# A change to a kernel

A Trainium2 kernel in raw Bass. Each change is traced through the code before it is run; then its result is given, and at the end why.

## The inputs

The reference program's inputs, by name, type and shape:

~~~text
x: float32 [32, 64, 1024]
itok_B_0_15: int32 [32]
condB_coeff: float32 [32]
mask_Bx4096x4096_ik1: int32 [32, 1024, 1024]
L0_cond_weights: float32 [16, 64, 64]
L0_cond2_W: float32 [1024, 1024]
L0_cond2_b: float32 [1024]
L0_ffn_w_int: int8 [1024, 1024]
L0_ffn_w_scale: float32 []
L0_ffn_bias: float32 [1024]
~~~

## The kernel

This version passes the check below. Parts that the changes do not touch are left out, as marked.

~~~python
from contextlib import ExitStack
import numpy as np
import concourse.bass as bass
from concourse import mybir
F32 = mybir.dt.float32
F32R = mybir.dt.float32r
BF16 = mybir.dt.bfloat16
I32 = mybir.dt.int32
I8 = mybir.dt.int8
U32 = mybir.dt.uint32
ALU = mybir.AluOpType
ACT = mybir.ActivationFunctionType
AX = mybir.AxisListType
P = 128
B, C, L = 32, 64, 1024
PAIRS = B * C // P
LAST = PAIRS - 1
HALF = L // 2
KC = L // P
QT = L // 4
TAU = QT + 2
TOPK = 6
NCOND = 16
MAGIC = 12582912.0
STEPS = 2 * KC
CHUNKS = PAIRS * STEPS
R = 12
LEAD = 2
X1_KEPT = PAIRS - 2
W1_CHUNK = CHUNKS - 12
W1_SLOT = W1_CHUNK % R
GAP = 104.0
KEEP = 0.8
DVE_STEPS = (1, 3, 4, 12, 13, 15)
def screen_tables():
    t = np.arange(QT) + 0.5
    k = 2 * np.arange(QT) + 1
    w = 2 * np.pi / L
    fwd = np.cos(w * np.outer(t, k)).reshape(2, P, QT).transpose(1, 0, 2).reshape(P, 2 * QT)
    inv = np.zeros((P, 2, TAU))
    inv[:, :, :QT + 1] = (2 / L * np.cos(w * np.outer(k, np.arange(QT + 1)))).reshape(2, P, QT + 1).transpose(1, 0, 2)
    return (np.ascontiguousarray(fwd, dtype=np.float32), inv.reshape(P, 2 * TAU).astype(np.float32),
            np.eye(P, dtype=np.float32))
def wait(eng, sem, value):
    if value > 0:
        eng.wait_ge(sem, value)
def by_dve(t):
    return (t - LEAD) % STEPS in DVE_STEPS
def dve_signs(t):
    return sum(by_dve(u) for u in range(t + 1))
def act_signs(t):
    return sum(not by_dve(u) for u in range(t + 1))
def rows_of(b):
    return slice(C * b, C * b + C)
def adaln_attn_ffn(nc, x_in, itok, coeff, mask, cond_w, w2t, b2, wqt, w_scale, bias, t_fwd, t_inv, t_eye, out):
    x_rows = x_in.rearrange("(n a) c t -> n (a c) t", a=2)
    out_rows = out.rearrange("(n a) c t -> n (a c) t", a=2)
    mask_units = mask.rearrange("b (u p k) o -> (b u) p k o", k=2, p=P)
    x1_dram = nc.dram_tensor("x1_scratch", (X1_KEPT, P, L), F32, kind="Internal").ap()
    with ExitStack() as ctx:
        place = {}
        def sb(name, shape, dt):
            place[name] = -(-nc.sbuf_base // 32) * 32
            return ctx.enter_context(nc.sbuf_tensor(name, shape, dt))
        def over(earlier, name, shape, dt, skip=0):
            return nc.alloc_sbuf_tensor_at(name, shape, dt, offset=place[earlier] + skip)
        def ps(name, shape):
            return ctx.enter_context(nc.psum_tensor(name, shape, F32))
        def sem(name):
            return ctx.enter_context(nc.semaphore(name))
        w_hi, w_lo = sb("w_hi", [P, KC, L], F32R), sb("w_lo", [P, KC, L], F32R)
        w_raw = over("w_lo", "w_raw", [P, KC, L], F32)
        h2t = sb("h2t", [P, PAIRS, KC, P], F32)
        ring = sb("ring", [P, R, L], F32R)
        ring_i = over("ring", "ring_i", [P, R, L], I32)
        xs = [sb(f"xs{q}", [P, KC, 4, C], F32R) for q in range(2)]
        xw = sb("xw", [P, KC, P], F32R)
# ... lines 78 to 80 left out
        eye = sb("eye", [P, P], F32)
        cond = [sb(f"cond{q}", [P, P], F32) for q in range(2)]
        coef = sb("coef", [P, B], F32)
# ... lines 84 to 98 left out
        prob = sb("prob", [P, 8], F32)
        lag = sb("lag", [P, 8], U32)
        part_sum = sb("part_sum", [P, 2], F32)
        bit_u = over("odd", "bit_u", [P, 10, 8], U32)
        bit, bit_not = (over("odd", name, [P, 10, 8], F32, at) for name, at in (("bit", 320), ("bit_not", 640)))
        spare = [over(f"xs{q}", f"spare{q}", [P, 2, L], F32) for q in range(2)]
        amax_cols = sb("amax_cols", [P, PAIRS + 1], F32)
        wsc, magic = sb("wsc", [P, 1], F32), sb("magic", [P, 1], F32)
        amax, amax_all, zero, rest, quot, xsc, inv_scale, both32 = (
            over("odd", name, [P, 1], F32, 32 * i) for i, name in enumerate(
                ["amax", "amax_all", "zero", "rest", "quot", "xsc", "inv_scale", "both32"]))
        both = over("odd", "both", [P, 1], BF16, 32 * 8)
        fwd_in = over("h2t", "fwd_in", [P, 2 * QT], F32, 15 * 4 * L)
        inv_in = over("h2t", "inv_in", [P, 2 * TAU], F32, 14 * 4 * L)
        x_pair2 = over("h2t", "x_pair2", [P, L], F32, 13 * 4 * L)
        warm = over("h2t", "warm", [P, HALF], BF16, 12 * 4 * L)
        w_words = [over("y", "w_words0", [P, KC // 2, L // 4], I32),
                   over("ring", "w_words1", [P, KC // 2, L // 4], I32, W1_SLOT * 4 * L)]
        w_bf_a = over("xs0", "w_bf_a", [P, KC // 2, L], BF16)
        w_bf_b = over("ring", "w_bf_b", [P, KC // 2, L], BF16, 6 * 4 * L)
        rnd = over("ring", "rnd", [P, 2, L], F32, 8 * 4 * L)
        q8 = over("ring", "q8", [P, 2, KC, P], BF16)
        acc = over("ring", "acc", [P, 2, L], BF16, 4 * L)
        scaled = over("ring", "scaled", [P, 2, L], BF16, 2 * 4 * L)
        back = over("w_hi", "back", [P, PAIRS, L], F32)
        dif = [ps(f"dif{q}", [P, 2, HALF]) for q in range(2)]
        lin = ps("lin", [P, 2, HALF])
        ab = ps("ab", [P, 2, HALF])
        prod = [dif[0], dif[1], lin, ab]
        def quarters(bank):
            return ab[:, bank, :].rearrange("p (k r) -> p k r", k=4)
        def w_bf(k):
            return w_bf_a[:, k, :] if k < KC // 2 else w_bf_b[:, k - KC // 2, :]
        def w_i8(k):
            return w_words[k // (KC // 2)][:].bitcast(I8)[:, k % (KC // 2), :]
        def x_of(pair):
            return x_pair2 if pair == 2 else x[pair % 2]
        def h2_of(pair):
            return h2t[:, pair].rearrange("p k r -> p (k r)")
        def x1_of(pair):
            return x[pair - X1_KEPT][:] if pair >= X1_KEPT else back[:, pair, :]
        tok_in, fwd_land, inv_land, eye_in, const_in, bias_in = map(
            sem, ["tok_in", "fwd_land", "inv_land", "eye_in", "const_in", "bias_in"])
# ... lines 142 to 146 left out
        wq_in, scale_in = [sem("wq_in0"), sem("wq_in1")], sem("scale_in")
        x1_back = [sem(f"x1_back{i}") for i in range(X1_KEPT)]
        stored = [sem(f"stored{i}") for i in range(4)]
        y_mm, dt_mm, f_mm, corr_mm, flag_mm, xt_mm, ht_mm = map(
            sem, ["y_mm", "dt_mm", "f_mm", "corr_mm", "flag_mm", "xt_mm", "ht_mm"])
        sign_used, lin_first, lin_mm = map(sem, ["sign_used", "lin_first", "lin_mm"])
        mm_done, last_mm = sem("mm_done"), sem("last_mm")
        y_sb, dt_sb, sq_sb, exp_sb, xt_hi_sb, xw_sb, act_sign, dif_sb, w_hi_sb = map(
            sem, ["y_sb", "dt_sb", "sq_sb", "exp_sb", "xt_hi_sb", "xw_sb", "act_sign", "dif_sb", "w_hi_sb"])
        last_part_sb, wq_act, first_rnd, rnd_sb, acc_sb, last_acc = map(
            sem, ["last_part_sb", "wq_act", "first_rnd", "rnd_sb", "acc_sb", "last_acc"])
        y_half = sem("y_half")
        warm_sb, odd_sb, fold_sb, other_sb, gap_sb, clear_sb, flag_sb, top_sb, x1_sb, xb_sb, general = map(
            sem, ["warm_sb", "odd_sb", "fold_sb", "other_sb", "gap_sb", "clear_sb", "flag_sb", "top_sb", "x1_sb",
                  "xb_sb", "general"])
        xt_lo_sb, dve_sign, s_sb, h2_sb, ht_sb, amax_sb, w_lo_sb = map(
            sem, ["xt_lo_sb", "dve_sign", "s_sb", "h2_sb", "ht_sb", "amax_sb", "w_lo_sb"])
        last_sum_sb, last_h2_sb, wq_dve, amax_row_sb, sc_sb, scales = map(
            sem, ["last_sum_sb", "last_h2_sb", "wq_dve", "amax_row_sb", "sc_sb", "scales"])
        first_low, first_q, low_sb, q_sb, scaled_sb, res_sb, last_scaled, last_res = map(
            sem, ["first_low", "first_q", "low_sb", "q_sb", "scaled_sb", "res_sb", "last_scaled", "last_res"])
        pool_const, table_sb, amax_all_sb = map(sem, ["pool_const", "table_sb", "amax_all_sb"])
        block = ctx.enter_context(nc.Block())
        @block.sync
        def _(sp):
            def load_mask(u):
                wait(sp, sign_used, 2 * u + 2 - R)
                i = 2 * u % R
                sp.dma_start(ring_i[:, i:i + 2, :], mask_units[u]).then_inc(mask_in[u % (R // 2)], 16)
            def load_cond(pair, b):
                v = sp.value_load(tok[0:1, 2 * pair + b:2 * pair + b + 1], min_val=0, max_val=NCOND - 1)
                if b == 0:
                    wait(sp, y_mm, pair - 1)
                sp.dma_start(cond[pair % 2][rows_of(b), rows_of(b)], cond_w[v]).then_inc(cond_in[pair % 2], 16)
            def load_w(k):
                sp.dma_start(w_raw[:, k, :], w2t[:, k, :]).then_inc(w_in[k], 16)
            sp.dma_start(tok[:], itok.rearrange("(a n) -> a n", a=1)).then_inc(tok_in, 16)
            load_mask(0)
            sp.wait_ge(tok_in, 16)
            sp.wait_ge(pool_const, 2)
            for pair in range(2):
                load_cond(pair, 0)
# ... lines 189 to 197 left out
            load_w(3)
            sp.dma_start(bias_row[:], bias.rearrange("(a n) -> a n", a=1).broadcast_to([P, L])).then_inc(bias_in, 16)
            load_w(4)
            load_mask(4)
# ... lines 202 to 204 left out
            load_w(7)
            sp.dma_start(wsc[:], w_scale.rearrange("(a n) -> a n", a=1).broadcast_to([P, 1])).then_inc(scale_in, 16)
            for p in range(PAIRS):
                n, m = p + 1, p + 2
                for s in range(STEPS):
# ... lines 210 to 216 left out
                    if s == 11 and p == PAIRS - 2:
                        sp.wait_ge(x1_sb, PAIRS)
                        sp.dma_start(w_words[0][:], wqt[:, 0:KC // 2, :]).then_inc(wq_in[0], 16)
                    if s == 5 and p == LAST:
                        sp.wait_ge(sign_used, W1_CHUNK + 1)
                        sp.dma_start(w_words[1][:], wqt[:, KC // 2:KC, :]).then_inc(wq_in[1], 16)
            sp.wait_ge(lin_mm, PAIRS)
            sp.wait_ge(x1_stored[0], 16 * (X1_KEPT // 2))
            sp.wait_ge(x1_stored[1], 16 * (X1_KEPT // 2))
            for pair in range(X1_KEPT):
                sp.dma_start(back[:, pair, :], x1_dram[pair]).then_inc(x1_back[pair], 16)
            for pair in range(PAIRS - 1):
                sp.wait_ge(res_sb, pair + 1)
                sp.dma_start(out_rows[pair], x1_of(pair)).then_inc(stored[pair % 4], 16)
            for i in range(2):
                cols = slice(i * HALF, (i + 1) * HALF)
                sp.wait_ge(last_res, i + 1)
                sp.dma_start(out_rows[LAST][:, cols], x1_of(LAST)[:, cols]).then_inc(stored[3], 16)
            for i in range(4):
                sp.wait_ge(stored[i], 16 * (PAIRS // 4 + (i == 3)))
        @block.tensor
        def _(pe):
            def keep_warm(count, dst, data):
                for _ in range(count):
                    pe.matmul(dst, data[:, 0:P], data, start=True, stop=True)
            def cond_y(m, dst=ab):
                pe.wait_ge(x_in_s[m % 2], 16 * (m // 2 + 1))
                pe.wait_ge(cond_in[m % 2], 32 * (m // 2 + 1))
                if m > 1:
                    pe.wait_ge(xt_hi_sb, 2 * m)
                    pe.wait_ge(xt_lo_sb, 2 * m)
                for i in range(2):
                    mm = pe.matmul(dst[:, i, :], cond[m % 2][:], x_of(m)[:, i * HALF:(i + 1) * HALF], start=True, stop=True)
                mm.then_inc(y_mm, 1)
# ... lines 251 to 263 left out
            def odd_correlation(n):
                pe.wait_ge(sq_sb, n + 1)
                for j in range(2):
                    mm = pe.matmul(ab[:, 0, 0:TAU], power_t[:, j, :], inv[:, j, :], start=(j == 0), stop=(j == 1))
                mm.then_inc(corr_mm, 1)
            def count_clear(n):
                pe.wait_ge(clear_sb, n + 1)
                pe.matmul(ab[0:1, 0, 0:1], clear[:], ones[:], start=True, stop=True).then_inc(flag_mm, 1)
            def transpose_x1(n):
                pe.wait_ge(x1_sb, n + 1)
                if n > 0:
                    wait(pe, ht_sb, 2 * (n - 1))
                for half in range(2):
                    for c in range(4):
                        k = 4 * half + c
                        mm = pe.transpose(quarters(half)[:, c, :], x_of(n)[:, 2 * P * (k // 2) + k % 2:2 * P * (k // 2 + 1):2], eye[:])
                    mm.then_inc(xt_mm, 1)
# ... lines 281 to 286 left out
            def difference(p, s):
# ... lines 288 to 299 left out
                for i in range(2):
                    mm = pe.matmul(dif[par][:, i, :], lhs, ring[:, t % R, i * HALF:(i + 1) * HALF],
                                   start=(c == 0), stop=(c == KC - 1))
                mm.then_inc(sign_used, 1)
            def linear(p, h):
                k, i = h // 2, h % 2
                if h == 0:
                    wait(pe, h2_sb, p)
                if h % 8 == 0:
                    pe.wait_ge(xw_sb, 2 * p + h // 8 + 1)
                if p == 0 and i == 0:
                    pe.wait_ge(w_hi_sb, k + 1)
                    pe.wait_ge(w_lo_sb, k + 1)
                if h == 0 and p == 0:
                    pe.wait_ge(y_sb, 2)
                lo = xs[p % 2][:, k, 1:3, :].rearrange("p a r -> p (a r)")
                cols = slice(i * HALF, (i + 1) * HALF)
                pe.matmul(lin[:, i, :], xw[:, k, :], w_hi[:, k, cols], start=(k == 0), stop=False)
                pe.matmul(lin[:, i, :], xw[:, k, :], w_lo[:, k, cols], start=False, stop=False)
                mm = pe.matmul(lin[:, i, :], lo, w_hi[:, k, cols], start=False, stop=(k == KC - 1))
                if h == 7:
                    mm.then_inc(lin_first, 1)
                if h == 15:
                    mm.then_inc(lin_mm, 1)
            def halves_at(p, s):
                if p == LAST:
                    return {4: [0], 5: [1, 2], 6: [3], 7: [4, 5], 8: [6], 9: [7, 8], 10: [9], 11: [10, 11], 12: [12],
                            13: [13, 14], 14: [15]}.get(s, [])
                if p == LAST - 1:
                    return {5: [0, 1], 6: [2], 7: [3, 4], 8: [5], 9: [6, 7], 10: [8], 11: [9, 10], 12: [11],
                            13: [12, 13], 14: [14], 15: [15]}.get(s, [])
                return [s - 5] if s >= 5 else []
            def linear_at(p, s):
                if s < 4 and 0 < p < LAST:
                    for h in ([11], [12], [13], [14, 15])[s]:
                        linear(p - 1, h)
                for h in halves_at(p, s):
                    linear(p, h)
            pe.wait_ge(warm_sb, 1)
            keep_warm(16, dif[1][:, 0, :], warm[:])
            cond_y(0)
            keep_warm(8, dif[1][:, 0, :], warm[:])
            pe.wait_ge(table_sb, 2)
            fold_transposed(0)
            keep_warm(3, dif[1][:, 0, :], warm[:])
            pe.wait_ge(table_sb, 3)
            spectrum(0)
            keep_warm(3, dif[1][:, 0, :], warm[:])
            pe.wait_ge(table_sb, 4)
            odd_correlation(0)
            keep_warm(4, dif[1][:, 0, :], warm[:])
# ... lines 351 to 355 left out
            for p in range(PAIRS):
                o, n, m = p - 1, p + 1, p + 2
                for s in range(STEPS):
# ... lines 359 to 372 left out
                    if s == 8 and o >= 0:
                        pe.wait_ge(ht_sb, 2 * o + 1)
                        transpose_h2(o, 1, 1)
                    if s == 11 and n < PAIRS:
                        transpose_x1(n)
                    if s == 14 and m < PAIRS:
                        cond_y(m)
            table = inv[:].rearrange("p a t -> p (a t)")[:, 0:HALF]
            pe.wait_ge(s_sb, B - 1)
            keep_warm(12, dif[0][:, 0, :], table)
            pe.wait_ge(ht_sb, 2 * LAST)
            for half in range(2):
                pe.wait_ge(last_h2_sb, half + 1)
                for c in range(4):
                    k = 4 * half + c
                    mm = pe.transpose(quarters(half)[:, c, :], h2t[:, LAST, k, :], eye[:])
                mm.then_inc(ht_mm, 1)
            keep_warm(32, dif[0][:, 0, :], table)
            pe.wait_ge(wq_dve, 5)
            pe.wait_ge(wq_act, 3)
            for pair in range(PAIRS):
                dst, b = prod[pair % 4], pair % 2
                if pair == 0:
                    for k in range(KC):
                        pe.wait_ge(q_sb if k >= KC // 2 else first_q, 1)
                        for i in range(2):
                            mm = pe.matmul(dst[:, i, :], q8[:, b, k, :], w_bf(k)[:, i * HALF:(i + 1) * HALF],
                                           start=(k == 0), stop=(k == KC - 1))
                    mm.then_inc(mm_done, 1)
                    continue
                pe.wait_ge(q_sb, pair + 1)
                wait(pe, acc_sb, pair - 3)
                for i in range(2):
                    for k in range(KC):
                        mm = pe.matmul(dst[:, i, :], q8[:, b, k, :], w_bf(k)[:, i * HALF:(i + 1) * HALF],
                                       start=(k == 0), stop=(k == KC - 1))
                    if pair == LAST:
                        mm.then_inc(last_mm, 1)
                if pair < LAST:
                    mm.then_inc(mm_done, 1)
        @block.scalar
        def _(act):
            def evac_y(m, src=ab):
                act.wait_ge(y_mm, m + 1)
                wait(act, x1_sb, m)
                nc.scalar.activation(y[:].rearrange("p (n c) -> p n c", n=2), src[:], ACT.Copy).then_inc(y_sb, 1)
            def evac_folded(n):
                act.wait_ge(dt_mm, n + 1)
                wait(act, f_mm, n)
                nc.scalar.activation(folded_t[:], quarters(0)[:, 0:2, :], ACT.Copy).then_inc(dt_sb, 1)
            def squares(n):
                act.wait_ge(f_mm, n + 1)
                wait(act, corr_mm, n)
                nc.scalar.activation(power_t[:], quarters(1)[:, 0:2, :], ACT.Square).then_inc(sq_sb, 1)
            def exponentials(n):
                act.wait_ge(top_sb, n + 1)
                nc.scalar.activation(expo[:, 0:TOPK], top[:, 0:TOPK], ACT.Exp, bias=neg_top[:, 0:1],
                                     accum_out=exp_sum[:, 0:1]).then_inc(exp_sb, 1)
# ... lines 431 to 437 left out
            def side_by_side(p, half):
                if half == 0:
                    wait(act, lin_first, p)
                else:
                    wait(act, lin_mm, p)
                ks = slice(4 * half, 4 * half + 4)
                act.wait_ge(xt_hi_sb, 2 * p + half + 1)
                nc.scalar.activation(xw[:, ks, :].rearrange("p k (a r) -> p k a r", a=2), xs[p % 2][:, ks, 0:4:3, :],
                                     ACT.Copy).then_inc(xw_sb, 1)
            def convert(t):
                if t < CHUNKS and not by_dve(t):
                    act.wait_ge(mask_in[t // 2 % (R // 2)], 16 * (t // R + 1))
                    nc.scalar.activation(ring[:, t % R, :], ring_i[:, t % R, :], ACT.Copy, scale=2.0, bias=-1.0)\
                        .then_inc(act_sign, 1)
            def scaled_other_part(b):
                act.wait_ge(sign_used, KC * b + KC)
                r, other_rows = rows_of(b % 2), rows_of(1 - b % 2)
                nc.scalar.activation(h2_of(b // 2)[r, :].rearrange("p (n c) -> p n c", n=2), dif[b % 2][other_rows],
                                     ACT.Copy, scale=coef[other_rows, b:b + 1]).then_inc(dif_sb, 1)
            def weights_high(k):
                act.wait_ge(w_in[k], 16)
                nc.scalar.activation(w_hi[:, k, :], w_raw[:, k, :], ACT.Copy).then_inc(w_hi_sb, 1)
            def integer_weights(k):
                act.wait_ge(wq_in[k // (KC // 2)], 16)
                nc.scalar.activation(w_bf(k), w_i8(k), ACT.Copy).then_inc(wq_act, 1)
            def load_x(pair):
                if pair > 2:
                    act.wait_ge(x1_stored[pair % 2], 16 * (pair // 2))
                act.dma_start(x_of(pair)[:], x_rows[pair]).then_inc(x_in_s[pair % 2], 16)
            def store_x1(n):
                act.wait_ge(xb_sb, n + 1)
                act.dma_start(x1_dram[n], x_of(n)[:]).then_inc(x1_stored[n % 2], 16)
            load_x(0)
            act.dma_start(eye[:], t_eye).then_inc(eye_in, 16)
            act.dma_start(fwd_in[:], t_fwd).then_inc(fwd_land, 16)
            act.dma_start(inv_in[:], t_inv).then_inc(inv_land, 16)
            load_x(1)
            act.wait_ge(y_mm, 1)
            nc.scalar.activation(y[:, HALF:L], ab[:, 1, :], ACT.Copy).then_inc(y_half, 1)
            act.wait_ge(odd_sb, 1)
            nc.scalar.activation(y[:, 0:HALF], ab[:, 0, :], ACT.Copy).then_inc(y_sb, 1)
            evac_folded(0)
            squares(0)
# ... lines 481 to 486 left out
            weights_high(1)
            weights_high(2)
            act.wait_ge(const_in, 32)
            for p in range(PAIRS):
                o, n, m = p - 1, p + 1, p + 2
                for s in range(STEPS):
                    if s == 0 and o >= 0:
                        scaled_other_part(2 * p - 1)
                    if s == 1:
                        side_by_side(p, 0)
                    if s == 3 and n < PAIRS:
                        evac_folded(n)
                    if s == 4:
                        side_by_side(p, 1)
                    if s == 5 and n < PAIRS:
                        squares(n)
                    if s == 10 and n < PAIRS:
                        exponentials(n)
                    if s == 12 and n < PAIRS:
# ... lines 506 to 509 left out
                        evac_y(m)
                    if s == 15 and n < X1_KEPT:
                        store_x1(n)
                    if s == 7 and p == 0:
                        store_x1(0)
                    convert(STEPS * p + s + LEAD)
                    if s == 9:
                        scaled_other_part(2 * p)
                    if p == 0 and s in (2, 3, 4, 6, 8):
                        weights_high({2: 3, 3: 4, 4: 5, 6: 6, 8: 7}[s])
                    if p == LAST and s in (11, 12, 13):
                        act.wait_ge(sign_used, CHUNKS - STEPS + 8)
                        integer_weights({11: 5, 12: 6, 13: 7}[s])
            act.wait_ge(sign_used, CHUNKS)
            act.wait_ge(ht_mm, 2 * LAST)
            for i in range(2):
                nc.scalar.activation(h2_of(LAST)[C:P, i * HALF:(i + 1) * HALF], dif[1][0:C, i, :], ACT.Copy,
                                     scale=coef[0:C, B - 1:B]).then_inc(last_part_sb, 1)
            act.wait_ge(scales, 1)
            def round_h2(pair):
                wait(act, q_sb, pair - 1)
                src = h2t[:, pair].rearrange("p k r -> p (k r)")
                parts = [(slice(0, HALF), first_rnd), (slice(HALF, L), rnd_sb)] if pair == 0 else [(slice(0, L), rnd_sb)]
                for cols, done in parts:
                    nc.scalar.activation(rnd[:, pair % 2, cols], src[:, cols], ACT.Identity, bias=magic[:, 0:1],
                                         scale=inv_scale[:, 0:1]).then_inc(done, 1)
            def evac(pair):
                act.wait_ge(mm_done, pair + 1)
                wait(act, scaled_sb, pair - 1)
                nc.scalar.activation(acc[:, pair % 2, :].rearrange("p (n c) -> p n c", n=2), prod[pair % 4][:],
                                     ACT.Copy).then_inc(acc_sb, 1)
            for pair in range(PAIRS):
                round_h2(pair)
# ... lines 543 to 546 left out
            for i in range(2):
                act.wait_ge(last_mm, i + 1)
                nc.scalar.activation(acc[:, 1, i * HALF:(i + 1) * HALF], prod[LAST % 4][:, i, :], ACT.Copy)\
                    .then_inc(last_acc, 1)
        @block.vector
        def _(dve):
            def folds(m):
                wait(dve, dt_mm, m)
                if m == 0:
                    dve.wait_ge(y_half, 1)
                    first, last = ab[:, 0, :], y[:, HALF:L]
                else:
                    dve.wait_ge(y_sb, m + 1)
                    first, last = y[:, 0:HALF], y[:, HALF:L]
                nc.vector.tensor_tensor(odd[:], first, last, ALU.subtract).then_inc(odd_sb, 1)
                dve.wait_ge(odd_sb, m + 1)
                first, last = odd[:, 0:QT], odd[:, HALF - 1:QT - 1:-1]
                nc.vector.tensor_tensor(fold[:], first, last, ALU.subtract).then_inc(fold_sb, 1)
# ... lines 565 to 577 left out
                def step(ins):
                    done[0] += 1
                    ins.then_inc(general, 1)
                    return done[0]
                def again():
                    dve.sem_clear(general)
                    done[0] = 0
# ... lines 585 to 663 left out
            def add_bias(n):
                if n == 0:
                    dve.wait_ge(bias_in, 16)
                dve.wait_ge(xt_mm, 2 * n + 2)
                nc.vector.tensor_tensor(x_of(n)[:], x_of(n)[:], bias_row[:], ALU.add).then_inc(xb_sb, 1)
            def convert(t):
                if t < CHUNKS and by_dve(t):
                    dve.wait_ge(mask_in[t // 2 % (R // 2)], 16 * (t // R + 1))
                    nc.vector.tensor_scalar(ring[:, t % R, :], ring_i[:, t % R, :], 2.0, -1.0, ALU.mult, ALU.add)\
                        .then_inc(dve_sign, 1)
            def both_parts(b):
                dve.wait_ge(dif_sb, b + 1)
                r = rows_of(b % 2)
                part = h2_of(b // 2)[r, :].rearrange("p (n c) -> p n c", n=2)
                nc.vector.scalar_tensor_tensor(out=part, in0=dif[b % 2][r], scalar=coef[r, b:b + 1], in1=part,
                                               op0=ALU.mult, op1=ALU.add).then_inc(s_sb, 1)
            def add_linear(o):
                dve.wait_ge(s_sb, 2 * o + 2)
                dve.wait_ge(lin_mm, o + 1)
                rows = h2_of(o).rearrange("p (n c) -> p n c", n=2)
                nc.vector.tensor_tensor(rows, lin[:], rows, ALU.add).then_inc(h2_sb, 1)
            def evac_h2(o, half, bank):
                dve.wait_ge(ht_mm, 2 * o + half + 1)
                ks = slice(4 * half, 4 * half + 4)
                nc.vector.tensor_tensor(h2t[:, o, ks, :], quarters(bank),
                                        bias2[:, ks].unsqueeze(2).broadcast_to([P, 4, P]), ALU.add).then_inc(ht_sb, 1)
            def abs_max(o):
                dve.wait_ge(ht_sb, 2 * o + 2)
                nc.vector.tensor_reduce(amax_cols[:, o:o + 1], h2t[:, o].rearrange("p k r -> p (k r)"), AX.X,
                                        ALU.max, apply_absolute_value=True).then_inc(amax_sb, 1)
            def weights_low(k):
                dve.wait_ge(w_hi_sb, k + 1)
                nc.vector.tensor_tensor(w_lo[:, k, :], w_raw[:, k, :], w_hi[:, k, :].bitcast(F32), ALU.subtract)\
                    .then_inc(w_lo_sb, 1)
            def integer_weights(k):
                dve.wait_ge(wq_in[k // (KC // 2)], 16)
                nc.vector.tensor_copy(w_bf(k), w_i8(k)).then_inc(wq_dve, 1)
            nc.vector.memset(warm[:], 1.0).then_inc(warm_sb, 1)
            nc.vector.memset(top[:], 0.0)
# ... lines 703 to 707 left out
            xt_low(0)
            folds(1)
            weights_low(0)
            weights_low(1)
            weights_low(2)
            dve.wait_ge(const_in, 32)
            for p in range(PAIRS):
                o, n, m = p - 1, p + 1, p + 2
                for s in range(STEPS):
                    if p == 0 and s == 5:
                        add_bias(0)
                    if s == 0 and o >= 0:
                        both_parts(2 * p - 1)
                    if s == (0 if p == LAST else 4) and o >= 0:
                        add_linear(o)
                    convert(STEPS * p + s + LEAD)
                    if p == 0 and s in (2, 3, 4, 6, 8):
                        weights_low({2: 3, 3: 4, 4: 5, 6: 6, 8: 7}[s])
                    if s == 7 and n < PAIRS:
                        screen(n)
                    if s == 7 and o >= 0:
                        evac_h2(o, 0, 1)
                    if s == 8 and n < PAIRS:
# ... lines 731 to 737 left out
                    if s == 12 and n < PAIRS:
                        xt_low(n)
                    if s == 13 and n < PAIRS:
                        add_bias(n)
                    if s == 15 and m < PAIRS:
                        folds(m)
                    if p == LAST and s in (5, 6, 11, 12, 14):
                        if s >= 11:
                            dve.wait_ge(sign_used, CHUNKS - STEPS + 8)
                        integer_weights({5: 0, 6: 1, 11: 2, 12: 3, 14: 4}[s])
            dve.wait_ge(lin_mm, PAIRS)
            for i in range(2):
                cols = slice(i * HALF, (i + 1) * HALF)
                dve.wait_ge(last_part_sb, i + 1)
                nc.vector.scalar_tensor_tensor(out=h2_of(LAST)[C:P, cols], in0=dif[1][C:P, i, :], scalar=coef[C:P, B - 1:B],
                                               in1=h2_of(LAST)[C:P, cols], op0=ALU.mult, op1=ALU.add).then_inc(last_sum_sb, 1)
                dve.wait_ge(last_sum_sb, i + 1)
                nc.vector.tensor_tensor(h2_of(LAST)[:, cols], lin[:, i, :], h2_of(LAST)[:, cols], ALU.add).then_inc(last_h2_sb, 1)
            for half in range(2):
                evac_h2(LAST, half, half)
                dve.wait_ge(ht_sb, 2 * LAST + half + 1)
                nc.vector.tensor_reduce(amax_cols[:, LAST + half:LAST + half + 1],
                                        h2t[:, LAST, 4 * half:4 * half + 4, :].rearrange("p k r -> p (k r)"), AX.X,
                                        ALU.max, apply_absolute_value=True).then_inc(amax_sb, 1)
            dve.wait_ge(amax_sb, PAIRS + 1)
            nc.vector.tensor_reduce(amax[:], amax_cols[:], AX.X, ALU.max).then_inc(amax_row_sb, 1)
            dve.wait_ge(amax_all_sb, 1)
            nc.vector.tensor_scalar(zero[:], amax_all[:], 0.0, None, ALU.is_equal)
            nc.vector.tensor_scalar(quot[:], amax_all[:], 1.0 / 127.0, None, ALU.mult).then_inc(sc_sb, 1)
            dve.wait_ge(sc_sb, 1)
            nc.vector.scalar_tensor_tensor(out=rest[:], in0=quot[:], scalar=-128.0, in1=amax_all[:],
                                           op0=ALU.mult, op1=ALU.add).then_inc(sc_sb, 1)
            dve.wait_ge(sc_sb, 2)
            nc.vector.tensor_tensor(rest[:], rest[:], quot[:], ALU.add).then_inc(sc_sb, 1)
            dve.wait_ge(sc_sb, 3)
            nc.vector.scalar_tensor_tensor(out=quot[:], in0=rest[:], scalar=1.0 / 127.0, in1=quot[:],
                                           op0=ALU.mult, op1=ALU.add).then_inc(sc_sb, 1)
            dve.wait_ge(sc_sb, 4)
            nc.vector.tensor_tensor(xsc[:], quot[:], zero[:], ALU.add).then_inc(sc_sb, 1)
            dve.wait_ge(sc_sb, 5)
            nc.vector.reciprocal(inv_scale[:], xsc[:]).then_inc(scales, 1)
            dve.wait_ge(scale_in, 16)
            nc.vector.tensor_tensor(both[:], xsc[:], wsc[:], ALU.mult).then_inc(sc_sb, 1)
            dve.wait_ge(sc_sb, 6)
            nc.vector.tensor_copy(both32[:], both[:]).then_inc(sc_sb, 1)
            dve.wait_ge(sc_sb, 7)
            def quantize(pair):
                b = pair % 2
# ... lines 786 to 818 left out
            for i in range(2):
                cols = slice(i * HALF, (i + 1) * HALF)
                dve.wait_ge(last_acc, i + 1)
                nc.vector.tensor_scalar(scaled[:, 1, cols], acc[:, 1, cols], both32[:, 0:1], None, ALU.mult)\
                    .then_inc(last_scaled, 1)
                dve.wait_ge(last_scaled, i + 1)
                nc.vector.tensor_tensor(x[1][:, cols], scaled[:, 1, cols], x[1][:, cols], ALU.add).then_inc(last_res, 1)
        @block.gpsimd
        def _(pool):
            for q in range(2):
                nc.gpsimd.memset(cond[q][:], 0.0).then_inc(pool_const, 1)
            nc.gpsimd.memset(magic[:], MAGIC)
            nc.gpsimd.memset(ones[:], 1.0).then_inc(table_sb, 1)
            pool.wait_ge(eye_in, 16)
            nc.gpsimd.tensor_copy(eye16[:], eye[:]).then_inc(table_sb, 1)
            pool.wait_ge(fwd_land, 16)
            nc.gpsimd.tensor_copy(fwd[:].rearrange("p k o -> p (k o)"), fwd_in[:]).then_inc(table_sb, 1)
            pool.wait_ge(inv_land, 16)
            nc.gpsimd.tensor_copy(inv[:].rearrange("p k o -> p (k o)"), inv_in[:]).then_inc(table_sb, 1)
            pool.wait_ge(amax_row_sb, 1)
            nc.gpsimd.partition_all_reduce(amax_all[:], amax[:], P, bass.bass_isa.ReduceOp.max).then_inc(amax_all_sb, 1)
def kernel(x, itok_B_0_15, condB_coeff, mask_Bx4096x4096_ik1, L0_cond_weights, L0_cond2_W, L0_cond2_b,
           L0_ffn_w_int, L0_ffn_w_scale, L0_ffn_bias):
    import concourse.bacc as bacc
    from concourse.bass_utils import run_bass_kernel_spmd as run
    fwd, inv, eye = screen_tables()
    def rows_to_partitions(a):
        return np.ascontiguousarray(a.reshape(KC, P, L).transpose(1, 0, 2))
    def row_pairs_to_partitions(a):
        return np.ascontiguousarray(a.reshape(KC // 2, P, 2, L).transpose(1, 0, 2, 3).reshape(P, KC, L))
    arrays = {
        "x": np.ascontiguousarray(x),
        "itok": np.ascontiguousarray(itok_B_0_15),
        "coeff": np.ascontiguousarray(condB_coeff),
        "mask": np.ascontiguousarray(mask_Bx4096x4096_ik1),
        "cond_w": np.ascontiguousarray(L0_cond_weights),
        "w2t": row_pairs_to_partitions(np.asarray(L0_cond2_W).T),
        "b2": np.ascontiguousarray(np.asarray(L0_cond2_b).reshape(KC, P).T),
        "wqt": rows_to_partitions(np.asarray(L0_ffn_w_int).T).view(np.int32),
        "w_scale": np.ascontiguousarray(np.asarray(L0_ffn_w_scale).reshape(1)),
        "bias": np.ascontiguousarray(L0_ffn_bias),
        "t_fwd": fwd, "t_inv": inv, "t_eye": eye,
    }
    nc = bacc.Bacc("TRN2", target_bir_lowering=False, num_devices=1, dynamic_dma_scratch_size=1024)
    args = [nc.dram_tensor(f"in_{k}", a.shape, mybir.dt.from_np(a.dtype), kind="ExternalInput").ap()
            for k, a in arrays.items()]
    out = nc.dram_tensor("out", (B, C, L), F32, kind="ExternalOutput").ap()
    adaln_attn_ffn(nc, *args, out)
    r = run(nc, [{f"in_{k}": a for k, a in arrays.items()}], core_ids=[0])
    return r.results[0]["out"]
~~~

## The check

Each version is built for the chip and then run in the instruction-level simulator with its race detector on. The run must end, and the outputs must be finite and agree with the reference within bounds. A version can fail by a data race, a semaphore race, a deadlock, NaN or inf, wrong values, a read of memory that it has not written, or a refusal by the build. The simulator fills memory that was never written with NaN and refuses most reads of bytes that still belong to an earlier tile.

## Change 1, to the kernel above

~~~diff
--- before.py
+++ after.py
@@ -31,6 +31,7 @@
 W1_SLOT = W1_CHUNK % R
 GAP = 104.0
 KEEP = 0.8
+LEFT = (5,) * 9 + (4, 3, 2, 1, 0, 0)
 DVE_STEPS = (1, 3, 4, 12, 13, 15)
 def screen_tables():
     t = np.arange(QT) + 0.5
@@ -50,6 +51,21 @@
     return sum(by_dve(u) for u in range(t + 1))
 def act_signs(t):
     return sum(not by_dve(u) for u in range(t + 1))
+def linear_halves(p, s):
+    left = LEFT[p - 1] if p > 0 else 0
+    found = []
+    if s < 4 and left:
+        before = range(2 * KC - left, 2 * KC)
+        found = [(p - 1, h) for h in ((11,), (12,), (13,), (14, 15))[s]] if left == 5 else [(p - 1, h) for h in before if h == 12 + s]
+    first = 3 if p > 0 and left == 0 else 5
+    count, steps = 2 * KC - LEFT[p], range(first, STEPS)
+    double = [u for u in (5, 7, 9, 10, 12) if u >= first][:count - len(steps)]
+    done = sum(1 + (u in double) for u in steps if u < s)
+    if s >= first:
+        found += [(p, h) for h in range(done, done + 1 + (s in double))]
+    return found
+LAST_HALVES = {1: (0,), 2: (1,), 3: (2, 3), 4: (4,), 5: (5, 6), 6: (7,), 7: (8, 9), 8: (10,), 9: (11, 12), 10: (13,),
+               11: (14, 15)}
 def rows_of(b):
     return slice(C * b, C * b + C)
 def adaln_attn_ffn(nc, x_in, itok, coeff, mask, cond_w, w2t, b2, wqt, w_scale, bias, t_fwd, t_inv, t_eye, out):
@@ -102,13 +118,14 @@
         bit_u = over("odd", "bit_u", [P, 10, 8], U32)
         bit, bit_not = (over("odd", name, [P, 10, 8], F32, at) for name, at in (("bit", 320), ("bit_not", 640)))
         spare = [over(f"xs{q}", f"spare{q}", [P, 2, L], F32) for q in range(2)]
-        amax_cols = sb("amax_cols", [P, PAIRS + 1], F32)
+        amax_cols = sb("amax_cols", [P, PAIRS + 2], F32)
+        both_rows = sb("both_rows", [P, C], F32)
         wsc, magic = sb("wsc", [P, 1], F32), sb("magic", [P, 1], F32)
         amax, amax_all, zero, rest, quot, xsc, inv_scale, both32 = (
             over("odd", name, [P, 1], F32, 32 * i) for i, name in enumerate(
                 ["amax", "amax_all", "zero", "rest", "quot", "xsc", "inv_scale", "both32"]))
         both = over("odd", "both", [P, 1], BF16, 32 * 8)
-        fwd_in = over("h2t", "fwd_in", [P, 2 * QT], F32, 15 * 4 * L)
+        fwd_in = over("h2t", "fwd_in", [P, 2 * QT], F32, 11 * 4 * L)
         inv_in = over("h2t", "inv_in", [P, 2 * TAU], F32, 14 * 4 * L)
         x_pair2 = over("h2t", "x_pair2", [P, L], F32, 13 * 4 * L)
         warm = over("h2t", "warm", [P, HALF], BF16, 12 * 4 * L)
@@ -120,6 +137,7 @@
         q8 = over("ring", "q8", [P, 2, KC, P], BF16)
         acc = over("ring", "acc", [P, 2, L], BF16, 4 * L)
         scaled = over("ring", "scaled", [P, 2, L], BF16, 2 * 4 * L)
+        last_dif = over("ring", "last_dif", [P, L], F32, (W1_SLOT + 1) * 4 * L)
         back = over("w_hi", "back", [P, PAIRS, L], F32)
         dif = [ps(f"dif{q}", [P, 2, HALF]) for q in range(2)]
         lin = ps("lin", [P, 2, HALF])
@@ -150,22 +168,22 @@
         y_mm, dt_mm, f_mm, corr_mm, flag_mm, xt_mm, ht_mm = map(
             sem, ["y_mm", "dt_mm", "f_mm", "corr_mm", "flag_mm", "xt_mm", "ht_mm"])
         sign_used, lin_first, lin_mm = map(sem, ["sign_used", "lin_first", "lin_mm"])
-        mm_done, last_mm = sem("mm_done"), sem("last_mm")
+        last_lin, last_t, mm_done, last_mm = map(sem, ["last_lin", "last_t", "mm_done", "last_mm"])
         y_sb, dt_sb, sq_sb, exp_sb, xt_hi_sb, xw_sb, act_sign, dif_sb, w_hi_sb = map(
             sem, ["y_sb", "dt_sb", "sq_sb", "exp_sb", "xt_hi_sb", "xw_sb", "act_sign", "dif_sb", "w_hi_sb"])
-        last_part_sb, wq_act, first_rnd, rnd_sb, acc_sb, last_acc = map(
-            sem, ["last_part_sb", "wq_act", "first_rnd", "rnd_sb", "acc_sb", "last_acc"])
+        last_dif0_sb, wq_act, first_rnd, rnd_sb, acc_sb, last_acc = map(
+            sem, ["last_dif0_sb", "wq_act", "first_rnd", "rnd_sb", "acc_sb", "last_acc"])
         y_half = sem("y_half")
         warm_sb, odd_sb, fold_sb, other_sb, gap_sb, clear_sb, flag_sb, top_sb, x1_sb, xb_sb, general = map(
             sem, ["warm_sb", "odd_sb", "fold_sb", "other_sb", "gap_sb", "clear_sb", "flag_sb", "top_sb", "x1_sb",
                   "xb_sb", "general"])
         xt_lo_sb, dve_sign, s_sb, h2_sb, ht_sb, amax_sb, w_lo_sb = map(
             sem, ["xt_lo_sb", "dve_sign", "s_sb", "h2_sb", "ht_sb", "amax_sb", "w_lo_sb"])
-        last_sum_sb, last_h2_sb, wq_dve, amax_row_sb, sc_sb, scales = map(
-            sem, ["last_sum_sb", "last_h2_sb", "wq_dve", "amax_row_sb", "sc_sb", "scales"])
+        rows_sb, before_last_sb, last_dif1_sb, wq_dve, amax_row_sb, sc_sb, scales = map(
+            sem, ["rows_sb", "before_last_sb", "last_dif1_sb", "wq_dve", "amax_row_sb", "sc_sb", "scales"])
         first_low, first_q, low_sb, q_sb, scaled_sb, res_sb, last_scaled, last_res = map(
             sem, ["first_low", "first_q", "low_sb", "q_sb", "scaled_sb", "res_sb", "last_scaled", "last_res"])
-        pool_const, table_sb, amax_all_sb = map(sem, ["pool_const", "table_sb", "amax_all_sb"])
+        pool_const, table_sb, zero_rows, amax_all_sb = map(sem, ["pool_const", "table_sb", "zero_rows", "amax_all_sb"])
         block = ctx.enter_context(nc.Block())
         @block.sync
         def _(sp):
@@ -220,7 +238,7 @@
                     if s == 5 and p == LAST:
                         sp.wait_ge(sign_used, W1_CHUNK + 1)
                         sp.dma_start(w_words[1][:], wqt[:, KC // 2:KC, :]).then_inc(wq_in[1], 16)
-            sp.wait_ge(lin_mm, PAIRS)
+            sp.wait_ge(last_lin, 2)
             sp.wait_ge(x1_stored[0], 16 * (X1_KEPT // 2))
             sp.wait_ge(x1_stored[1], 16 * (X1_KEPT // 2))
             for pair in range(X1_KEPT):
@@ -321,20 +339,27 @@
                     mm.then_inc(lin_first, 1)
                 if h == 15:
                     mm.then_inc(lin_mm, 1)
-            def halves_at(p, s):
+            def last_linear(h):
+                i, k = h // KC, h % KC
+                if h == 0 or h == KC // 2:
+                    pe.wait_ge(xw_sb, 2 * LAST + h // 4 + 1)
+                if h == KC:
+                    pe.wait_ge(h2_sb, LAST)
+                dst = (ab[:, 0, :], lin[:, 1, :])[i]
+                lo = xs[LAST % 2][:, k, 1:3, :].rearrange("p a r -> p (a r)")
+                cols = slice(i * HALF, (i + 1) * HALF)
+                pe.matmul(dst, xw[:, k, :], w_hi[:, k, cols], start=(k == 0), stop=False)
+                pe.matmul(dst, xw[:, k, :], w_lo[:, k, cols], start=False, stop=False)
+                mm = pe.matmul(dst, lo, w_hi[:, k, cols], start=False, stop=(k == KC - 1))
+                if k == KC - 1:
+                    mm.then_inc(last_lin, 1)
+            def linear_at(p, s):
                 if p == LAST:
-                    return {4: [0], 5: [1, 2], 6: [3], 7: [4, 5], 8: [6], 9: [7, 8], 10: [9], 11: [10, 11], 12: [12],
-                            13: [13, 14], 14: [15]}.get(s, [])
-                if p == LAST - 1:
-                    return {5: [0, 1], 6: [2], 7: [3, 4], 8: [5], 9: [6, 7], 10: [8], 11: [9, 10], 12: [11],
-                            13: [12, 13], 14: [14], 15: [15]}.get(s, [])
-                return [s - 5] if s >= 5 else []
-            def linear_at(p, s):
-                if s < 4 and 0 < p < LAST:
-                    for h in ([11], [12], [13], [14, 15])[s]:
-                        linear(p - 1, h)
-                for h in halves_at(p, s):
-                    linear(p, h)
+                    for h in LAST_HALVES.get(s, ()):
+                        last_linear(h)
+                else:
+                    for pair, h in linear_halves(p, s):
+                        linear(pair, h)
             pe.wait_ge(warm_sb, 1)
             keep_warm(16, dif[1][:, 0, :], warm[:])
             cond_y(0)
@@ -377,19 +402,26 @@
                         transpose_x1(n)
                     if s == 14 and m < PAIRS:
                         cond_y(m)
+                    if s == 13 and p == LAST:
+                        pe.wait_ge(before_last_sb, 2)
+                        pe.wait_ge(ht_sb, 2 * LAST)
+                        for half in range(2):
+                            for c in range(4):
+                                mm = pe.transpose(quarters(half)[:, c, :], h2t[:, LAST, 4 * half + c, :], eye[:])
+                            mm.then_inc(ht_mm, 1)
             table = inv[:].rearrange("p a t -> p (a t)")[:, 0:HALF]
             pe.wait_ge(s_sb, B - 1)
-            keep_warm(12, dif[0][:, 0, :], table)
-            pe.wait_ge(ht_sb, 2 * LAST)
-            for half in range(2):
-                pe.wait_ge(last_h2_sb, half + 1)
-                for c in range(4):
-                    k = 4 * half + c
-                    mm = pe.transpose(quarters(half)[:, c, :], h2t[:, LAST, k, :], eye[:])
-                mm.then_inc(ht_mm, 1)
-            keep_warm(32, dif[0][:, 0, :], table)
-            pe.wait_ge(wq_dve, 5)
-            pe.wait_ge(wq_act, 3)
+            keep_warm(2, dif[0][:, 0, :], table)
+            pe.wait_ge(rows_sb, 2)
+            for half, there in enumerate([last_dif0_sb, last_dif1_sb]):
+                pe.wait_ge(there, 1)
+                for k in range(4 * half, 4 * half + 4):
+                    mm = pe.matmul(lin[:, half, (k % 4) * C:(k % 4 + 1) * C], last_dif[:, k * P:(k + 1) * P],
+                                   both_rows[:], start=True, stop=True)
+                mm.then_inc(last_t, 1)
+            keep_warm(20, dif[0][:, 0, :], table)
+            pe.wait_ge(wq_dve, 3)
+            pe.wait_ge(wq_act, 5)
             for pair in range(PAIRS):
                 dst, b = prod[pair % 4], pair % 2
                 if pair == 0:
@@ -490,13 +522,13 @@
             for p in range(PAIRS):
                 o, n, m = p - 1, p + 1, p + 2
                 for s in range(STEPS):
-                    if s == 0 and o >= 0:
+                    if s == 0 and 0 <= o < LAST - 1:
                         scaled_other_part(2 * p - 1)
-                    if s == 1:
+                    if s == 1 and p < LAST:
                         side_by_side(p, 0)
                     if s == 3 and n < PAIRS:
                         evac_folded(n)
-                    if s == 4:
+                    if s == 4 and p < LAST:
                         side_by_side(p, 1)
                     if s == 5 and n < PAIRS:
                         squares(n)
@@ -513,18 +545,22 @@
                     if s == 7 and p == 0:
                         store_x1(0)
                     convert(STEPS * p + s + LEAD)
+                    if s == 0 and p == LAST:
+                        side_by_side(p, 0)
+                        scaled_other_part(2 * p - 1)
+                    if s == 2 and p == LAST:
+                        side_by_side(p, 1)
                     if s == 9:
                         scaled_other_part(2 * p)
                     if p == 0 and s in (2, 3, 4, 6, 8):
                         weights_high({2: 3, 3: 4, 4: 5, 6: 6, 8: 7}[s])
-                    if p == LAST and s in (11, 12, 13):
+                    if p == LAST and s in (12, 13, 14):
                         act.wait_ge(sign_used, CHUNKS - STEPS + 8)
-                        integer_weights({11: 5, 12: 6, 13: 7}[s])
+                        integer_weights(s - 9)
             act.wait_ge(sign_used, CHUNKS)
-            act.wait_ge(ht_mm, 2 * LAST)
-            for i in range(2):
-                nc.scalar.activation(h2_of(LAST)[C:P, i * HALF:(i + 1) * HALF], dif[1][0:C, i, :], ACT.Copy,
-                                     scale=coef[0:C, B - 1:B]).then_inc(last_part_sb, 1)
+            nc.scalar.activation(last_dif[:, 0:HALF], dif[1][:, 0, :], ACT.Copy).then_inc(last_dif0_sb, 1)
+            integer_weights(6)
+            integer_weights(7)
             act.wait_ge(scales, 1)
             def round_h2(pair):
                 wait(act, q_sb, pair - 1)
@@ -691,6 +727,17 @@
                 dve.wait_ge(ht_sb, 2 * o + 2)
                 nc.vector.tensor_reduce(amax_cols[:, o:o + 1], h2t[:, o].rearrange("p k r -> p (k r)"), AX.X,
                                         ALU.max, apply_absolute_value=True).then_inc(amax_sb, 1)
+            def abs_max_of(part, column):
+                nc.vector.tensor_reduce(amax_cols[:, column:column + 1], part, AX.XY, ALU.max,
+                                        apply_absolute_value=True).then_inc(amax_sb, 1)
+            def add_last_linear(i):
+                dve.wait_ge(last_lin, i + 1)
+                dve.wait_ge(s_sb, B - 1)
+                dve.wait_ge(zero_rows, 1)
+                cols = slice(i * HALF, (i + 1) * HALF)
+                part = (ab[:, 0, :], lin[:, 1, :])[i]
+                nc.vector.tensor_tensor(h2_of(LAST)[:, cols], part, h2_of(LAST)[:, cols], ALU.add)\
+                    .then_inc(before_last_sb, 1)
             def weights_low(k):
                 dve.wait_ge(w_hi_sb, k + 1)
                 nc.vector.tensor_tensor(w_lo[:, k, :], w_raw[:, k, :], w_hi[:, k, :].bitcast(F32), ALU.subtract)\
@@ -711,16 +758,22 @@
             weights_low(1)
             weights_low(2)
             dve.wait_ge(const_in, 32)
+            dve.wait_ge(eye_in, 16)
+            nc.vector.tensor_tensor(both_rows[:], eye[:, 0:C], eye[:, C:P], ALU.add).then_inc(rows_sb, 1)
+            dve.wait_ge(rows_sb, 1)
+            nc.vector.tensor_scalar(both_rows[:], both_rows[:], coef[:, B - 1:B], None, ALU.mult).then_inc(rows_sb, 1)
             for p in range(PAIRS):
                 o, n, m = p - 1, p + 1, p + 2
                 for s in range(STEPS):
                     if p == 0 and s == 5:
                         add_bias(0)
-                    if s == 0 and o >= 0:
+                    if s == 0 and 0 <= o < LAST - 1:
                         both_parts(2 * p - 1)
-                    if s == (0 if p == LAST else 4) and o >= 0:
+                    if s == (4 if p < LAST - 1 else 2) and o >= 0:
                         add_linear(o)
                     convert(STEPS * p + s + LEAD)
+                    if s == 1 and p == LAST:
+                        both_parts(2 * p - 1)
                     if p == 0 and s in (2, 3, 4, 6, 8):
                         weights_low({2: 3, 3: 4, 4: 5, 6: 6, 8: 7}[s])
                     if s == 7 and n < PAIRS:
@@ -741,25 +794,27 @@
                         add_bias(n)
                     if s == 15 and m < PAIRS:
                         folds(m)
-                    if p == LAST and s in (5, 6, 11, 12, 14):
-                        if s >= 11:
-                            dve.wait_ge(sign_used, CHUNKS - STEPS + 8)
-                        integer_weights({5: 0, 6: 1, 11: 2, 12: 3, 14: 4}[s])
-            dve.wait_ge(lin_mm, PAIRS)
-            for i in range(2):
-                cols = slice(i * HALF, (i + 1) * HALF)
-                dve.wait_ge(last_part_sb, i + 1)
-                nc.vector.scalar_tensor_tensor(out=h2_of(LAST)[C:P, cols], in0=dif[1][C:P, i, :], scalar=coef[C:P, B - 1:B],
-                                               in1=h2_of(LAST)[C:P, cols], op0=ALU.mult, op1=ALU.add).then_inc(last_sum_sb, 1)
-                dve.wait_ge(last_sum_sb, i + 1)
-                nc.vector.tensor_tensor(h2_of(LAST)[:, cols], lin[:, i, :], h2_of(LAST)[:, cols], ALU.add).then_inc(last_h2_sb, 1)
+                    if p == LAST and s in (5, 6, 8):
+                        integer_weights({5: 0, 6: 1, 8: 2}[s])
+                    if p == LAST and s in (11, 12):
+                        add_last_linear(s - 11)
             for half in range(2):
                 evac_h2(LAST, half, half)
-                dve.wait_ge(ht_sb, 2 * LAST + half + 1)
-                nc.vector.tensor_reduce(amax_cols[:, LAST + half:LAST + half + 1],
-                                        h2t[:, LAST, 4 * half:4 * half + 4, :].rearrange("p k r -> p (k r)"), AX.X,
-                                        ALU.max, apply_absolute_value=True).then_inc(amax_sb, 1)
-            dve.wait_ge(amax_sb, PAIRS + 1)
+            dve.wait_ge(ht_sb, 2 * LAST + 2)
+            abs_max_of(h2t[:, LAST, :, 0:C], LAST)
+            dve.wait_ge(sign_used, CHUNKS)
+            nc.vector.tensor_copy(last_dif[:, HALF:L], dif[1][:, 1, :]).then_inc(last_dif1_sb, 1)
+            for half in range(2):
+                ks = slice(4 * half, 4 * half + 4)
+                dve.wait_ge(last_t, half + 1)
+                nc.vector.tensor_tensor(h2t[:, LAST, ks, C:P],
+                                        lin[:, half, 0:4 * C].rearrange("p (k r) -> p k r", k=4),
+                                        h2t[:, LAST, ks, C:P], ALU.add)\
+                    .then_inc(ht_sb, 1)
+            for half in range(2):
+                dve.wait_ge(ht_sb, 2 * LAST + half + 3)
+                abs_max_of(h2t[:, LAST, 4 * half:4 * half + 4, C:P], PAIRS + half)
+            dve.wait_ge(amax_sb, PAIRS + 2)
             nc.vector.tensor_reduce(amax[:], amax_cols[:], AX.X, ALU.max).then_inc(amax_row_sb, 1)
             dve.wait_ge(amax_all_sb, 1)
             nc.vector.tensor_scalar(zero[:], amax_all[:], 0.0, None, ALU.is_equal)
@@ -835,6 +890,8 @@
             nc.gpsimd.tensor_copy(fwd[:].rearrange("p k o -> p (k o)"), fwd_in[:]).then_inc(table_sb, 1)
             pool.wait_ge(inv_land, 16)
             nc.gpsimd.tensor_copy(inv[:].rearrange("p k o -> p (k o)"), inv_in[:]).then_inc(table_sb, 1)
+            pool.wait_ge(table_sb, 4)
+            nc.gpsimd.memset(h2_of(LAST)[C:P, :], 0.0).then_inc(zero_rows, 1)
             pool.wait_ge(amax_row_sb, 1)
             nc.gpsimd.partition_all_reduce(amax_all[:], amax[:], P, bass.bass_isa.ReduceOp.max).then_inc(amax_all_sb, 1)
 def kernel(x, itok_B_0_15, condB_coeff, mask_Bx4096x4096_ik1, L0_cond_weights, L0_cond2_W, L0_cond2_b,
~~~

### Trace

1. Hunks in order:
   - `LEFT`, `linear_halves` and `LAST_HALVES` give a new placement of the linear halves.
   - `amax_cols` grows to 18 columns, and `both_rows` [128,64] F32 is new.
   - `fwd_in` moves from h2t slot 15 to slot 11. `last_dif` lies on ring slot 5.
   - New semaphores: `last_lin`, `last_t`, `last_dif0_sb`, `last_dif1_sb`, `rows_sb`, `before_last_sb`, `zero_rows`. Gone: `last_part_sb`, `last_sum_sb`, `last_h2_sb`.
   - SP waits `last_lin` 2 before loading `back`.
   - PE: `last_linear` writes `ab[:,0]` and `lin[:,1]`. Pair 15 is transposed at s=13, and a `both_rows` product is formed at the end.
   - ACT and DVE: the steps of pair 15 move, `integer_weights` is divided anew, and batch 31 gets a new tail.
   - Pool: a memset of `h2_of(LAST)[C:P]`.

2. Does `linear_halves` issue each half once?
   - `LEFT` has 9+6=15 entries, used for p=0..14.
   - p=0: first=5, count 11, no doubles, so h=0..10 at s=5..15. p=1: 11, 12, 13, then 14 and 15 at s=0..3.
   - p=10: left=4 gives h=12..15 at s=0..3. Count is 13 over 11 steps, with doubles 5 and 7, so h=0..12.
   - p=13: h=15 of pair 12 at s=3, then 16 halves over 11 steps with 5 doubles.
   - p=14: `LEFT[13]`=0, first=3, 13 steps, doubles 5, 7, 9, giving 16 halves.
   - `lin_mm` reaches 15 at p=14, s=15. Every half appears once and in order.

3. Can pair 14's start at s=3 hang or overwrite `lin`? `linear(14,0)` waits `h2_sb` 14 and `xw_sb` 29. DVE runs `add_linear(13)` at s=2, which needs `lin_mm` 14 (p=13, s=15) and `s_sb` 28 (`both_parts(27)` at s=0). ACT's `side_by_side(14,0)` at s=1 needs `lin_first` 14. h=8 falls at s=9 and needs `xw_sb` 30, from ACT s=4. No cycle.

4. Pair 15's operands: `last_linear(0)` at s=1 waits only `xw_sb` 31, yet reads the low parts `xs[1][:, k, 1:3]` and overwrites `ab` bank 0.
   - `xw_sb` 31 follows `xt_hi_sb` 31, which covers the ACT side.
   - The low parts come from DVE's `xt_low(15)` at p=14, s=12. After it DVE runs `convert(239)`, since (239-2)%16=13 is in `DVE_STEPS`.
   - PE multiplies chunk 239 at p=14, s=15, before any `last_linear`. The wait inside `difference` is left out, but PE cannot read that ring slot soundly without a wait that covers the conversion, in this kernel the one on `dve_sign`. The Trainium skill's page "PSUM — Partial Sum Buffer" describes the VectorE queue as strict FIFO, so that conversion's completion stands behind `xt_low`.
   - The order therefore rests on `dve_sign`, part of it in an omitted line.

5. `xw` reuse and progress at p=15: ACT s=0 waits `lin_first` 15, then `sign_used` 240. ACT s=2 waits `lin_mm` 15. Both are reached by the end of p=14. DVE `both_parts(29)` at s=1 takes `dif_sb` 30, and `add_linear(14)` at s=2 takes `s_sb` 30 and `lin_mm` 15. PE's h=8 at s=7 waits `h2_sb` 15 before writing `lin` bank 1. h=7 at s=6 makes `last_lin` 1; h=15 at s=11 makes it 2.

6. Bank sharing in `ab`: the printed `transpose_h2(o, 1, 1)` and `evac_h2(o, 0, 1)` use bank 1, while `last_linear` accumulates in bank 0. By the PSUM page a start flag clears bits only in its own 2 KiB bank, so the group at s=1..6 keeps its partial sums.

7. Does s=11..13 form a cycle?
   - DVE s=11 waits `last_lin` 1, `s_sb` 31 and `zero_rows`. `both_parts(30)` stands in the omitted DVE lines. Those lines precede the new call in a step and lie between the s=8 and s=12 blocks; ACT supplies its part at s=9. Its exact step is not printed.
   - DVE s=12 runs `convert(254)` first, then waits `last_lin` 2, from PE s=11.
   - PE s=13 waits `before_last_sb` 2 and `ht_sb` 30. Chunk 255, converted by DVE at s=13, is needed only at PE s=15.
   - No cycle among the printed lines.

8. Who fills `h2_of(15)` before it is read? Rows 0:64 come from `scaled_other_part(30)` and `both_parts(30)`. Rows 64:128 come from Pool's memset after `table_sb` 4, and `zero_rows` is waited. `add_last_linear` adds `ab` bank 0 and `lin` bank 1, each with a single PSUM input. The s=13 transposes raise `ht_mm` to 31 and 32, matching `evac_h2(LAST, ...)`. Half 0's evacuation writes k=0..3 while PE reads k=4..7, so they are disjoint.

9. `fwd_in` in slot 11 spans 2 KiB. `inv_in` (14), `x_pair2` (13) and `warm` (12) lie elsewhere. Its copy precedes `table_sb` 3, on which PE waits before `spectrum(0)`, long before pair 11 writes the slot. Some declarations are omitted; no printed one uses slot 11.

10. `last_dif` in slot 5: its last chunk is 245, and 255 lands in slot 3. ACT and DVE both wait `sign_used` 256. `w_words1` is slot 4, `w_bf_b` slots 6 and 7, `rnd` 8 and 9, and `q8`/`acc`/`scaled` 0..2. No overlap. ACT reads `dif[1]` bank 0 and DVE bank 1, so the two engines do not collide.

11. Is batch 31's value right?
   - `both_rows[r,c]` is `coef[r,31]` where r%64=c. DVE writes it after `const_in` and `eye_in`, with `rows_sb` between the two operations; PE waits `rows_sb` 2.
   - `last_dif[:, kP:(k+1)P].T @ both_rows` has shape [128,64]: both row halves added, scaled and transposed.
   - Four products occupy columns 0..255 of a bank, each complete on its own, so cleared bits do no harm.
   - DVE adds them to `h2t[:,15,ks,C:P]`, which already has the bias once. Operands are F32 in both positions.

12. PSUM reuse at the end: `lin` bank 0 was freed by `h2_sb` 15 and bank 1 by `before_last_sb` 2. Warm matmuls write `dif[0]` after `s_sb` 31. Pair 1 writes `dif[1]` after both `last_dif` waits. Pair 2 writes `lin` after `q_sb` 3, which follows DVE's additions.

13. Counts: `amax_sb` is 15+1+2=18, equal to `PAIRS + 2`, and columns 0..17 are all written. `wq_dve` is k=0,1,2, so 3. `wq_act` is k=3..7, so 5. DVE's k=2 at s=8 writes xs0, whose pair-14 readers ended by `lin_mm` 15 and `sign_used` 240. ACT's k=4,5 go into slot 6 after `sign_used` 248, which frees chunk 246. `ht_sb` reaches 34, and the reductions wait 33 and 34.

14. `back` covers `w_hi` and `w_lo`. `last_lin` 2 comes from the last matmul on either. The SBUF growth is 256 bytes plus padding; the full total cannot be formed with declarations omitted.

15. Weighing: no printed line gives a fault. The riskiest new access is `last_linear(0)` at s=1, reading low parts and overwriting `ab` bank 0. `xw_sb` 31 and chunk 239's `dve_sign` close it. What remains is the omitted place of `both_parts(30)` and the space total. The forecast is a pass.

Verdict before the run: it passes the check (chance of passing: 85 in 100).

### Result

The version passed the check. It also gave the right result on a Trainium2 chip.

## Why change 1 passed

A near version failed with a data race:

~~~text
RaceCondition: Serialization hazard (Pool instruction with Q7 core 4 writing SBUF partitions 64-79 then Pool instruction with Q7 core 0 writing SBUF partitions 64-79): the earlier instruction is Pool instruction #11 and engine Pool is only synchronized with Pool instructions through #4 when the current instruction issues; two Q7 cores both reading, or both writing, the same 16 SBUF partitions at the same time can corrupt data and hang the Pool engine (seen on trn2 hardware). Make the Pool engine wait for the earlier instruction's completion before it issues the current one.
Earlier instruction:
[cut]
~~~

From that version to this one:

~~~diff
--- before.py
+++ after.py
@@ -417,6 +417,6 @@
                 pe.wait_ge(there, 1)
                 for k in range(4 * half, 4 * half + 4):
-                    mm = pe.matmul(lin[:, 0, k * C:(k + 1) * C], last_dif[:, k * P:(k + 1) * P], both_rows[:],
-                                   start=True, stop=True)
+                    mm = pe.matmul(lin[:, half, (k % 4) * C:(k % 4 + 1) * C], last_dif[:, k * P:(k + 1) * P],
+                                   both_rows[:], start=True, stop=True)
                 mm.then_inc(last_t, 1)
             keep_warm(20, dif[0][:, 0, :], table)
@@ -805,9 +805,10 @@
             dve.wait_ge(sign_used, CHUNKS)
             nc.vector.tensor_copy(last_dif[:, HALF:L], dif[1][:, 1, :]).then_inc(last_dif1_sb, 1)
-            rows = lin[:, 0, :].rearrange("p (k r) -> p k r", k=KC)
             for half in range(2):
                 ks = slice(4 * half, 4 * half + 4)
                 dve.wait_ge(last_t, half + 1)
-                nc.vector.tensor_tensor(h2t[:, LAST, ks, C:P], rows[:, ks, :], h2t[:, LAST, ks, C:P], ALU.add)\
+                nc.vector.tensor_tensor(h2t[:, LAST, ks, C:P],
+                                        lin[:, half, 0:4 * C].rearrange("p (k r) -> p k r", k=4),
+                                        h2t[:, LAST, ks, C:P], ALU.add)\
                     .then_inc(ht_sb, 1)
             for half in range(2):
@@ -890,4 +891,5 @@
             pool.wait_ge(inv_land, 16)
             nc.gpsimd.tensor_copy(inv[:].rearrange("p k o -> p (k o)"), inv_in[:]).then_inc(table_sb, 1)
+            pool.wait_ge(table_sb, 4)
             nc.gpsimd.memset(h2_of(LAST)[C:P, :], 0.0).then_inc(zero_rows, 1)
             pool.wait_ge(amax_row_sb, 1)
~~~

The easiest place to break is the new Pool memset of `h2_of(LAST)[C:P, :]`. A Pool compute instruction counts its Q7 cores from the operand's start partition (a settled fact). The memset starts at 64, so its core 0 writes partitions 64-79. The copy into `inv` starts at 0, so there core 4 writes 64-79. By the GPSIMD page of the Trainium skill, consecutive Pool instructions are no barrier between Q7 cores.

The near version lacks `pool.wait_ge(table_sb, 4)`. Its message names exactly this shape: core 4, then core 0, both writing 64-79. It gives the earlier instruction as Pool #11, with Pool synchronized only through #4. That #11 is the `inv` copy is likely, since the text is cut before the operands.

The added wait closes it. The four `table_sb` increments come from the `ones` memset, `eye16`, `fwd` and `inv`, so 4 includes the last copy's completion. The later `partition_all_reduce` waits `amax_row_sb`, which DVE raises only after its `zero_rows` wait.

The rule that decides the case comes from the message together with the settled core count. The simulator and the one chip run passed.

The trace in hindsight. The pass was reached without the deciding check. Step 8 quotes the memset "after `table_sb` 4" but only to show who fills the rows. Step 15 names `last_linear(0)` as the riskiest access, and no step compares the Pool memset with the copy before it or counts Q7 cores. Steps 4 and 7 leaned on left-out lines (the wait in `difference`, the place of `both_parts(30)`), and steps 9 and 14 on omitted declarations. The run settles those doubts for this version: no race or hang was found, and the build found space.

To carry over. When a change adds a Pool compute instruction whose operand starts at another partition than the previous one's, count the Q7 cores from each start and check that Pool waits for the earlier instruction's completion.
